# A change to a kernel

A Trainium2 kernel in raw Bass. Each change is traced through the code before it is run; then its result is given, and at the end why.

## The kernel

This version passes the check below.

~~~python
import concourse.bass as bass
from concourse import mybir
from contextlib import ExitStack
BATCH, DIM = 512, 128
TABLES = 26
FEATURES = TABLES + 1
P = 128
TILES = BATCH // P
HIDDEN1, HIDDEN2 = 512, 256
H1C, H2C = HIDDEN1 // P, HIDDEN2 // P
SLOTS = 34
STAT0, STAT = 2, 32
MOVING = 29
REPEATED = SLOTS - FEATURES
CLASS_FEATURE = list(range(FEATURES))
GROUPS = [list(range(s, min(s + 4, FEATURES))) for s in range(0, FEATURES, 4)]
RECTS = [(2, 27, 1, 5, False), (2, 19, 6, 8, False), (21, 8, 6, 8, True)]
PAIRS = FEATURES * (FEATURES - 1) // 2
PAIR_TILES = [(at, min(P, PAIRS - at)) for at in range(0, PAIRS, P)]
def pair_rows():
    rows = []
    for c0, nc_, k0, nk, _ in RECTS:
        for c in range(c0, c0 + nc_):
            for k in range(k0, k0 + nk):
                i, j = sorted((CLASS_FEATURE[c % FEATURES], CLASS_FEATURE[(c + k) % FEATURES]))
                rows.append(DIM + i * FEATURES - i * (i + 1) // 2 + j - i - 1)
    return rows
def dlrm_tower_kernel(nc, dense, ids, tables, w_dense, w_pairs, b1, w2, b2, w3, out):
    f32, i32 = mybir.dt.float32, mybir.dt.int32
    ALU, ACT = mybir.AluOpType, mybir.ActivationFunctionType
    with ExitStack() as ctx:
        def sb(name, shape, dt=f32):
            return ctx.enter_context(nc.sbuf_tensor(name, shape, dt))
        def ps(name, shape):
            return ctx.enter_context(nc.psum_tensor(name, shape, f32))
        def sem(name):
            return ctx.enter_context(nc.semaphore(name))
        ids_sb = sb("ids_sb", [P, TILES, TABLES], i32)
        rows = sb("rows", [P, TILES, FEATURES, DIM])
        feat = sb("feat", [DIM, TILES, P, SLOTS])
        gram = sb("gram", [P, 2, MOVING, STAT])
        pairs = sb("pairs", [P, 2, len(PAIR_TILES) * P])
        pairs_t = sb("pairs_t", [P, 2, len(PAIR_TILES), P])
        ident = sb("ident", [P, P])
        w1d = sb("w1d", [P, 2, HIDDEN1])
        w1x = sb("w1x", [P, HIDDEN1])
        w1p = sb("w1p", [P, len(PAIR_TILES), HIDDEN1])
        w2_sb = sb("w2_sb", [P, H1C, HIDDEN2])
        w3_sb = sb("w3_sb", [P, H2C])
        b1_sb = sb("b1_sb", [P, H1C])
        b2_sb = sb("b2_sb", [P, H2C])
        h1 = sb("h1", [P, 2, H1C, P])
        h2 = sb("h2", [P, 2, H2C, P])
        y_sb = sb("y_sb", [1, BATCH])
        rows_ps = ps("rows_ps", [P, 2, 4, P])
        gram_ps = ps("gram_ps", [P, P // 4, STAT])
        pairs_ps = ps("pairs_ps", [P, 4, P])
        h1_ps = ps("h1_ps", [P, H1C, P])
        h2_ps = ps("h2_ps", [P, H1C, P])
        y_ps = ps("y_ps", [P, 512])
        ids_in, dense_in, w1_in, w2_in = sem("ids_in"), sem("dense_in"), sem("w1_in"), sem("w2_in")
        gathered = [[sem(f"gathered_{t}_{g}") for g in range(len(GROUPS))] for t in range(TILES)]
        ident_zero, ident_ready = sem("ident_zero"), sem("ident_ready")
        w1x_ready = sem("w1x_ready")
        rows_turned, feat_ready = sem("rows_turned"), sem("feat_ready")
        gram_done, gram_ready, packed = sem("gram_done"), sem("gram_ready"), sem("packed")
        pairs_turned, pairs_ready = sem("pairs_turned"), sem("pairs_ready")
        h1_done, h1_ready, h2_done, h2_ready = sem("h1_done"), sem("h1_ready"), sem("h2_done"), sem("h2_ready")
        y_done, y_ready, stored = sem("y_done"), sem("y_ready"), sem("stored")
        NG = len(GROUPS)
        block = ctx.enter_context(nc.Block())
        @block.sync
        def _(sp):
            sp.dma_start(ids_sb[:, :, :], ids.rearrange("(t p) f -> p t f", p=P)).then_inc(ids_in, 16)
            sp.dma_start(rows[:, :, 0, :], dense.rearrange("(t p) d -> p t d", p=P)).then_inc(dense_in, 16)
            sp.dma_start(w1d[:, :, :], w_dense.rearrange("(s p) n -> p s n", p=P)).then_inc(w1_in, 16)
            for n, (at, count) in enumerate(PAIR_TILES):
                sp.dma_start(w1p[0:count, n, :], w_pairs[at:at + count, :]).then_inc(w1_in, 16)
            sp.dma_start(b1_sb[:, :], b1).then_inc(w1_in, 16)
            sp.dma_start(w2_sb[:, :, :], w2.rearrange("(c p) n -> p c n", p=P)).then_inc(w2_in, 16)
            sp.dma_start(b2_sb[:, :], b2).then_inc(w2_in, 16)
            sp.dma_start(w3_sb[:, :], w3).then_inc(w2_in, 16)
            sp.wait_ge(y_ready, TILES)
            sp.dma_start(out.rearrange("b o -> o b"), y_sb[:, :]).then_inc(stored, 16)
            sp.wait_ge(stored, 16)
        @block.gpsimd
        def _(pool):
            pool.wait_ge(ident_zero, 1)
            nc.gpsimd.affine_select(out=ident[:, :], in_=ident[:, :], compare_op=ALU.not_equal, fill=1.0, base=0,
                                    pattern=[[-1, P]], channel_multiplier=1).then_inc(ident_ready, 1)
            pool.wait_ge(ids_in, 16)
            for t in range(TILES):
                for g, group in enumerate(GROUPS):
                    for c in group:
                        f = CLASS_FEATURE[c]
                        if f == 0:
                            continue
                        nc.gpsimd.indirect_dma_start(
                            rows[:, t, c, :], None, tables[f - 1],
                            bass.IndirectOffsetOnAxis(ap=ids_sb[:, t, f - 1:f], axis=0),
                        ).then_inc(gathered[t][g], 16)
        @block.tensor
        def _(pe):
            def turn_rows(t):
                for g, group in enumerate(GROUPS):
                    n = t * NG + g
                    if n == 0:
                        pe.wait_ge(dense_in, 16)
                    pe.wait_ge(gathered[t][g], 16 * sum(CLASS_FEATURE[c] > 0 for c in group))
                    if n >= 2:
                        pe.wait_ge(feat_ready, n - 1)
                    for s, c in enumerate(group):
                        last = nc.tensor.transpose(rows_ps[:, n % 2, s, :], rows[:, t, c, :], ident[:, :])
                    last.then_inc(rows_turned, 1)
            def gram_products(t):
                pe.wait_ge(feat_ready, (t + 1) * NG)
                if t >= 1:
                    pe.wait_ge(gram_ready, t)
                for i in range(P // 4):
                    for j in range(4):
                        b = 32 * j + i
                        last = nc.tensor.matmul(gram_ps[32 * j:32 * j + STAT, i, 0:MOVING],
                                                feat[:, t, b, STAT0:STAT0 + STAT], feat[:, t, b, 0:MOVING],
                                                start=True, stop=True)
                last.then_inc(gram_done, 1)
            def tower(t):
                u = t % 2
                pe.wait_ge(packed, t + 1)
                if t >= 1:
                    pe.wait_ge(pairs_ready, t)
                for n, (at, count) in enumerate(PAIR_TILES):
                    last = nc.tensor.transpose(pairs_ps[0:count, n, :], pairs[:, u, at:at + count], ident[:, :])
                last.then_inc(pairs_turned, 1)
                if t == 0:
                    pe.wait_ge(w1_in, 16 * (2 + len(PAIR_TILES)))
                    pe.wait_ge(w1x_ready, 1)
                pe.wait_ge(pairs_ready, t + 1)
                if t >= 1:
                    pe.wait_ge(h1_ready, t)
                for m in range(H1C):
                    nc.tensor.matmul(h1_ps[:, m, :], w1x[:, m * P:(m + 1) * P], feat[:, t, :, 0],
                                     start=True, stop=False)
                    for n, (at, count) in enumerate(PAIR_TILES):
                        last = nc.tensor.matmul(h1_ps[:, m, :], w1p[0:count, n, m * P:(m + 1) * P],
                                                pairs_t[0:count, u, n, :], start=False,
                                                stop=n == len(PAIR_TILES) - 1)
                last.then_inc(h1_done, 1)
                if t == 0:
                    pe.wait_ge(w2_in, 48)
                pe.wait_ge(h1_ready, t + 1)
                if t >= 1:
                    pe.wait_ge(h2_ready, t)
                for m in range(H2C):
                    for k in range(H1C):
                        last = nc.tensor.matmul(h2_ps[:, m, :], w2_sb[:, k, m * P:(m + 1) * P], h1[:, u, k, :],
                                                start=k == 0, stop=k == H1C - 1)
                last.then_inc(h2_done, 1)
                pe.wait_ge(h2_ready, t + 1)
                if t >= 1:
                    pe.wait_ge(y_ready, t)
                for k in range(H2C):
                    last = nc.tensor.matmul(y_ps[0:1, 0:P], w3_sb[:, k:k + 1], h2[:, u, k, :],
                                            start=k == 0, stop=k == H2C - 1)
                last.then_inc(y_done, 1)
            pe.wait_ge(ident_ready, 1)
            for t in range(TILES):
                turn_rows(t)
                gram_products(t)
                tower(t)
        @block.scalar
        def _(act):
            for t in range(TILES):
                for g, group in enumerate(GROUPS):
                    n = t * NG + g
                    act.wait_ge(rows_turned, n + 1)
                    c0, k = group[0], len(group)
                    again = min(c0 + k, REPEATED) - c0
                    if again > 0:
                        nc.scalar.copy(feat[:, t, :, FEATURES + c0:FEATURES + c0 + again].rearrange("d b s -> d s b"),
                                       rows_ps[:, n % 2, 0:again, :])
                    nc.scalar.copy(feat[:, t, :, c0:c0 + k].rearrange("d b s -> d s b"),
                                   rows_ps[:, n % 2, 0:k, :]).then_inc(feat_ready, 1)
                act.wait_ge(h1_done, t + 1)
                for m in range(H1C):
                    last = nc.scalar.activation(h1[:, t % 2, m, :], h1_ps[:, m, :], ACT.Relu, bias=b1_sb[:, m:m + 1])
                last.then_inc(h1_ready, 1)
                act.wait_ge(h2_done, t + 1)
                if t == 0:
                    act.wait_ge(w2_in, 48)
                for m in range(H2C):
                    last = nc.scalar.activation(h2[:, t % 2, m, :], h2_ps[:, m, :], ACT.Relu, bias=b2_sb[:, m:m + 1])
                last.then_inc(h2_ready, 1)
                act.wait_ge(y_done, t + 1)
                nc.scalar.copy(y_sb[0:1, t * P:(t + 1) * P], y_ps[0:1, 0:P]).then_inc(y_ready, 1)
        @block.vector
        def _(dve):
            nc.vector.memset(ident[:, :], 0.0).then_inc(ident_zero, 1)
            dve.wait_ge(w1_in, 16 * (2 + len(PAIR_TILES)))
            nc.vector.tensor_tensor(w1x[:, :], w1d[:, 0, :], w1d[:, 1, :], ALU.add).then_inc(w1x_ready, 1)
            for t in range(TILES):
                u = t % 2
                dve.wait_ge(gram_done, t + 1)
                nc.vector.transpose(gram[:, u, :, :], gram_ps[:, :, 0:MOVING].rearrange("p i c -> p c i")
                                    ).then_inc(gram_ready, 1)
                dve.wait_ge(gram_ready, t + 1)
                if t >= 2:
                    dve.wait_ge(pairs_turned, t - 1)
                flat = gram[:, u, :, :].rearrange("p c r -> p (c r)")
                at = 0
                for c0, cols, k0, dists, mirrored in RECTS:
                    if mirrored:
                        first = STAT * (c0 + k0 - FEATURES) + c0 - STAT0
                    else:
                        first = STAT * c0 + c0 + k0 - STAT0
                    v = flat[:, 0:cols * dists]
                    src = bass.AP(v.tensor, v.offset + first, [list(v.ap[0]), [STAT + 1, cols], [STAT if mirrored else 1, dists]])
                    last = nc.vector.tensor_copy(
                        pairs[:, u, at:at + cols * dists].rearrange("p (c k) -> p c k", c=cols), src)
                    at += cols * dists
                last.then_inc(packed, 1)
                dve.wait_ge(pairs_turned, t + 1)
                for n, (at, count) in enumerate(PAIR_TILES):
                    last = nc.vector.tensor_copy(pairs_t[0:count, u, n, :], pairs_ps[0:count, n, :])
                last.then_inc(pairs_ready, 1)
def kernel(**inputs):
    import numpy as np
    import concourse.bacc as bacc
    from concourse import mybir as mb
    from concourse.bass_utils import run_bass_kernel_spmd
    nc = bacc.Bacc("TRN2", target_bir_lowering=False, num_devices=1)
    arrays = {}
    def given(name, a):
        a = np.ascontiguousarray(a)
        arrays[name] = a
        return nc.dram_tensor(name, a.shape, mb.dt.from_np(a.dtype), kind="ExternalInput").ap()
    w1 = np.asarray(inputs["W_top1"])
    args = [
        given("dense", inputs["r_dense_features"]),
        given("ids", inputs["ids"]),
        [given(f"tbl_{n}", inputs[f"tbl_{n}"]) for n in range(TABLES)],
        given("w_dense", np.concatenate([w1[:DIM], w1[DIM + PAIRS:]])),
        given("w_pairs", w1[pair_rows()]),
        given("b1", np.asarray(inputs["b_top1"]).reshape(H1C, P).T),
        given("w2", inputs["W_top2"]),
        given("b2", np.asarray(inputs["b_top2"]).reshape(H2C, P).T),
        given("w3", np.asarray(inputs["W_top3"]).reshape(H2C, P).T),
    ]
    out = nc.dram_tensor("out", (BATCH, 1), mb.dt.float32, kind="ExternalOutput").ap()
    dlrm_tower_kernel(nc, *args, out)
    done = run_bass_kernel_spmd(nc, [arrays], core_ids=[0])
    return done.results[0]["out"]
~~~

## The check

Each version is built for the chip and then run in the instruction-level simulator with its race detector on. The run must end, and the outputs must be finite and agree with the reference within bounds. A version can fail by a data race, a semaphore race, a deadlock, NaN or inf, wrong values, a read of memory that it has not written, or a refusal by the build. The simulator fills memory that was never written with NaN and refuses most reads of bytes that still belong to an earlier tile. The race detector takes semaphore waits and drains, with what follows from them, as order. Queue order serves between TensorE's matmuls and transposes, except in the row-tile case below; on another engine it does not order a compute instruction's write after an earlier compute instruction's read, whatever the distance. It also counts as data races, when nothing orders them, two engines on one PSUM bank and 32-partition quadrant, reads included; two matmuls from different row tiles of one tiling mode into one bank and quadrant; and two Pool instructions in which different Q7 cores both read or both write the same 16 partitions, the cores being counted from each operand's start partition. A wait on an engine's compute instruction covers its earlier compute instructions. Most reads of SBUF or PSUM bytes last written under another tensor's name are refused, padding included.

## Change 1, to the kernel above

~~~diff
--- before.py
+++ after.py
@@ -12,8 +12,16 @@
 STAT0, STAT = 2, 32
 MOVING = 29
 REPEATED = SLOTS - FEATURES
-CLASS_FEATURE = list(range(FEATURES))
-GROUPS = [list(range(s, min(s + 4, FEATURES))) for s in range(0, FEATURES, 4)]
+ROWS_OF = {5: 1000, 8: 1000, 11: 1000, 18: 1000, 24: 1000, 0: 1250, 2: 1250, 3: 1250}
+ONE_HOT = list(ROWS_OF)
+GATHERED = [n for n in range(TABLES) if n not in ONE_HOT]
+CHUNK = 125
+MOST_CHUNKS = max(ROWS_OF.values()) // CHUNK
+CLASS_FEATURE = [0] + [1 + n for n in ONE_HOT + GATHERED]
+GATHER0 = 1 + len(ONE_HOT)
+GROUPS = [list(range(c, min(c + 4, FEATURES))) for c in range(GATHER0, FEATURES, 4)]
+FILL = [GROUPS[0:2], GROUPS[2:3], GROUPS[3:4], GROUPS[4:]]
+HOT_RING = 6
 RECTS = [(2, 27, 1, 5, False), (2, 19, 6, 8, False), (21, 8, 6, 8, True)]
 PAIRS = FEATURES * (FEATURES - 1) // 2
 PAIR_TILES = [(at, min(P, PAIRS - at)) for at in range(0, PAIRS, P)]
@@ -25,8 +33,8 @@
                 i, j = sorted((CLASS_FEATURE[c % FEATURES], CLASS_FEATURE[(c + k) % FEATURES]))
                 rows.append(DIM + i * FEATURES - i * (i + 1) // 2 + j - i - 1)
     return rows
-def dlrm_tower_kernel(nc, dense, ids, tables, w_dense, w_pairs, b1, w2, b2, w3, out):
-    f32, i32 = mybir.dt.float32, mybir.dt.int32
+def dlrm_tower_kernel(nc, dense, ids, hot_ids, tables, w_dense, w_pairs, b1, w2, b2, w3, out):
+    f32, i32, f32r = mybir.dt.float32, mybir.dt.int32, mybir.dt.float32r
     ALU, ACT = mybir.AluOpType, mybir.ActivationFunctionType
     with ExitStack() as ctx:
         def sb(name, shape, dt=f32):
@@ -36,11 +44,19 @@
         def sem(name):
             return ctx.enter_context(nc.semaphore(name))
         ids_sb = sb("ids_sb", [P, TILES, TABLES], i32)
-        rows = sb("rows", [P, TILES, FEATURES, DIM])
-        feat = sb("feat", [DIM, TILES, P, SLOTS])
-        gram = sb("gram", [P, 2, MOVING, STAT])
-        pairs = sb("pairs", [P, 2, len(PAIR_TILES) * P])
-        pairs_t = sb("pairs_t", [P, 2, len(PAIR_TILES), P])
+        hot_ids_sb = sb("hot_ids_sb", [CHUNK, len(ONE_HOT), BATCH], i32)
+        table = sb("table", [CHUNK, 3, MOST_CHUNKS, DIM])
+        table_hi = sb("table_hi", [CHUNK, 2, MOST_CHUNKS, DIM], f32r)
+        table_lo = sb("table_lo", [CHUNK, 2, MOST_CHUNKS, DIM], f32r)
+        hot = sb("hot", [CHUNK, HOT_RING, BATCH], f32r)
+        row_no_int = sb("row_no_int", [CHUNK, 2, MOST_CHUNKS], i32)
+        row_no = sb("row_no", [CHUNK, 2, MOST_CHUNKS])
+        dense_sb = sb("dense_sb", [P, TILES, DIM])
+        rows = sb("rows", [P, 2, len(GATHERED), DIM])
+        feat = sb("feat", [DIM, BATCH, SLOTS])
+        gram = sb("gram", [P, MOVING, STAT])
+        pairs = sb("pairs", [P, PAIRS])
+        pairs_t = sb("pairs_t", [P, len(PAIR_TILES), P])
         ident = sb("ident", [P, P])
         w1d = sb("w1d", [P, 2, HIDDEN1])
         w1x = sb("w1x", [P, HIDDEN1])
@@ -49,30 +65,52 @@
         w3_sb = sb("w3_sb", [P, H2C])
         b1_sb = sb("b1_sb", [P, H1C])
         b2_sb = sb("b2_sb", [P, H2C])
-        h1 = sb("h1", [P, 2, H1C, P])
-        h2 = sb("h2", [P, 2, H2C, P])
+        h1 = sb("h1", [P, H1C, P])
+        h2 = sb("h2", [P, H2C, P])
         y_sb = sb("y_sb", [1, BATCH])
         rows_ps = ps("rows_ps", [P, 2, 4, P])
         gram_ps = ps("gram_ps", [P, P // 4, STAT])
         pairs_ps = ps("pairs_ps", [P, 4, P])
-        h1_ps = ps("h1_ps", [P, H1C, P])
-        h2_ps = ps("h2_ps", [P, H1C, P])
-        y_ps = ps("y_ps", [P, 512])
+        dense_ps = ps("dense_ps", [P, TILES, P])
+        h2_ps = ps("h2_ps", [P, H2C, 4 * P])
+        y_ps = h2_ps[0:1, 0, P:2 * P]
+        h1_ps = [dense_ps[:, 0, :], gram_ps[:, 0:4, :].rearrange("p a b -> p (a b)"),
+                 gram_ps[:, P // 8:P // 8 + 4, :].rearrange("p a b -> p (a b)"), pairs_ps[:, 0, :]]
+        hot_ps = [h2_ps[:, 1, :], pairs_ps[:, :, :].rearrange("p a b -> p (a b)")]
         ids_in, dense_in, w1_in, w2_in = sem("ids_in"), sem("dense_in"), sem("w1_in"), sem("w2_in")
+        hot_ids_in = [sem(f"hot_ids_in_{q}") for q in range(len(ONE_HOT))]
+        table_in = [sem(f"table_in_{q}") for q in range(len(ONE_HOT))]
         gathered = [[sem(f"gathered_{t}_{g}") for g in range(len(GROUPS))] for t in range(TILES)]
         ident_zero, ident_ready = sem("ident_zero"), sem("ident_ready")
+        row_no_int_ready, row_no_ready = sem("row_no_int_ready"), sem("row_no_ready")
+        hi_ready, lo_ready, hot_ready, hot_used = sem("hi_ready"), sem("lo_ready"), sem("hot_ready"), sem("hot_used")
+        dense_turned, hot_done, hot_feat_ready = sem("dense_turned"), sem("hot_done"), sem("hot_feat_ready")
         w1x_ready = sem("w1x_ready")
         rows_turned, feat_ready = sem("rows_turned"), sem("feat_ready")
         gram_done, gram_ready, packed = sem("gram_done"), sem("gram_ready"), sem("packed")
         pairs_turned, pairs_ready = sem("pairs_turned"), sem("pairs_ready")
-        h1_done, h1_ready, h2_done, h2_ready = sem("h1_done"), sem("h1_ready"), sem("h2_done"), sem("h2_ready")
+        h1_done, h1_even, h1_odd = sem("h1_done"), sem("h1_even"), sem("h1_odd")
+        h2_done, h2_even, h2_odd = sem("h2_done"), sem("h2_even"), sem("h2_odd")
         y_done, y_ready, stored = sem("y_done"), sem("y_ready"), sem("stored")
         NG = len(GROUPS)
+        def chunks(q):
+            return ROWS_OF[ONE_HOT[q]] // CHUNK
+        def chunks_before(q):
+            return sum(chunks(n) for n in range(q))
         block = ctx.enter_context(nc.Block())
         @block.sync
         def _(sp):
             sp.dma_start(ids_sb[:, :, :], ids.rearrange("(t p) f -> p t f", p=P)).then_inc(ids_in, 16)
-            sp.dma_start(rows[:, :, 0, :], dense.rearrange("(t p) d -> p t d", p=P)).then_inc(dense_in, 16)
+            def load_table(q):
+                rows_of = tables[ONE_HOT[q]].rearrange("(p k) d -> p k d", p=CHUNK)
+                for lo, hi in ((0, 112), (112, CHUNK)):
+                    sp.dma_start(table[lo:hi, q % 3, 0:chunks(q), :], rows_of[lo:hi]).then_inc(table_in[q], 16)
+                sp.dma_start(hot_ids_sb[:, q, :], hot_ids[q:q + 1, :].partition_broadcast(CHUNK)
+                             ).then_inc(hot_ids_in[q], 16)
+            load_table(0)
+            sp.dma_start(dense_sb[:, :, :], dense.rearrange("(t p) d -> p t d", p=P)).then_inc(dense_in, 16)
+            load_table(1)
+            load_table(2)
             sp.dma_start(w1d[:, :, :], w_dense.rearrange("(s p) n -> p s n", p=P)).then_inc(w1_in, 16)
             for n, (at, count) in enumerate(PAIR_TILES):
                 sp.dma_start(w1p[0:count, n, :], w_pairs[at:at + count, :]).then_inc(w1_in, 16)
@@ -80,148 +118,253 @@
             sp.dma_start(w2_sb[:, :, :], w2.rearrange("(c p) n -> p c n", p=P)).then_inc(w2_in, 16)
             sp.dma_start(b2_sb[:, :], b2).then_inc(w2_in, 16)
             sp.dma_start(w3_sb[:, :], w3).then_inc(w2_in, 16)
+            for q in range(3, len(ONE_HOT)):
+                sp.wait_ge(lo_ready, q - 2)
+                load_table(q)
             sp.wait_ge(y_ready, TILES)
             sp.dma_start(out.rearrange("b o -> o b"), y_sb[:, :]).then_inc(stored, 16)
             sp.wait_ge(stored, 16)
         @block.gpsimd
         def _(pool):
+            for n, k in enumerate((8, 10)):
+                last = nc.gpsimd.iota(row_no_int[:, n, 0:k], pattern=[[1, k]], base=0, channel_multiplier=k)
+            last.then_inc(row_no_int_ready, 1)
             pool.wait_ge(ident_zero, 1)
             nc.gpsimd.affine_select(out=ident[:, :], in_=ident[:, :], compare_op=ALU.not_equal, fill=1.0, base=0,
                                     pattern=[[-1, P]], channel_multiplier=1).then_inc(ident_ready, 1)
             pool.wait_ge(ids_in, 16)
             for t in range(TILES):
                 for g, group in enumerate(GROUPS):
+                    if t >= 2:
+                        pool.wait_ge(rows_turned, (t - 2) * NG + g + 1)
                     for c in group:
                         f = CLASS_FEATURE[c]
-                        if f == 0:
-                            continue
                         nc.gpsimd.indirect_dma_start(
-                            rows[:, t, c, :], None, tables[f - 1],
+                            rows[:, t % 2, c - GATHER0, :], None, tables[f - 1],
                             bass.IndirectOffsetOnAxis(ap=ids_sb[:, t, f - 1:f], axis=0),
                         ).then_inc(gathered[t][g], 16)
         @block.tensor
         def _(pe):
-            def turn_rows(t):
-                for g, group in enumerate(GROUPS):
+            def turn_dense():
+                pe.wait_ge(ident_ready, 1)
+                pe.wait_ge(dense_in, 16)
+                for t in range(TILES):
+                    last = nc.tensor.transpose(dense_ps[:, t, :], dense_sb[:, t, :], ident[:, :])
+                last.then_inc(dense_turned, 1)
+            def hot_products(q):
+                if q >= 2:
+                    pe.wait_ge(hot_feat_ready, q - 1)
+                pe.wait_ge(hi_ready, q + 1)
+                pe.wait_ge(lo_ready, q + 1)
+                for k in range(chunks(q)):
+                    n = chunks_before(q) + k
+                    pe.wait_ge(hot_ready, n + 1)
+                    nc.tensor.matmul(hot_ps[q % 2], table_hi[:, q % 2, k, :], hot[:, n % HOT_RING, :],
+                                     start=k == 0, stop=False)
+                    last = nc.tensor.matmul(hot_ps[q % 2], table_lo[:, q % 2, k, :], hot[:, n % HOT_RING, :],
+                                            start=False, stop=k == chunks(q) - 1)
+                    last.then_inc(hot_used, 1)
+            def turn_rows(t, groups):
+                for group in groups:
+                    g = GROUPS.index(group)
                     n = t * NG + g
-                    if n == 0:
-                        pe.wait_ge(dense_in, 16)
-                    pe.wait_ge(gathered[t][g], 16 * sum(CLASS_FEATURE[c] > 0 for c in group))
+                    pe.wait_ge(gathered[t][g], 16 * len(group))
                     if n >= 2:
                         pe.wait_ge(feat_ready, n - 1)
                     for s, c in enumerate(group):
-                        last = nc.tensor.transpose(rows_ps[:, n % 2, s, :], rows[:, t, c, :], ident[:, :])
+                        last = nc.tensor.transpose(rows_ps[:, n % 2, s, :], rows[:, t % 2, c - GATHER0, :], ident[:, :])
                     last.then_inc(rows_turned, 1)
             def gram_products(t):
                 pe.wait_ge(feat_ready, (t + 1) * NG)
+                if t == 0:
+                    pe.wait_ge(hot_feat_ready, 1 + len(ONE_HOT))
                 if t >= 1:
                     pe.wait_ge(gram_ready, t)
                 for i in range(P // 4):
                     for j in range(4):
-                        b = 32 * j + i
+                        b = t * P + 32 * j + i
                         last = nc.tensor.matmul(gram_ps[32 * j:32 * j + STAT, i, 0:MOVING],
-                                                feat[:, t, b, STAT0:STAT0 + STAT], feat[:, t, b, 0:MOVING],
+                                                feat[:, b, STAT0:STAT0 + STAT], feat[:, b, 0:MOVING],
                                                 start=True, stop=True)
                 last.then_inc(gram_done, 1)
-            def tower(t):
-                u = t % 2
+            def turn_pairs(t):
                 pe.wait_ge(packed, t + 1)
                 if t >= 1:
-                    pe.wait_ge(pairs_ready, t)
+                    pe.wait_ge(h1_odd, 2 * t)
                 for n, (at, count) in enumerate(PAIR_TILES):
-                    last = nc.tensor.transpose(pairs_ps[0:count, n, :], pairs[:, u, at:at + count], ident[:, :])
+                    last = nc.tensor.transpose(pairs_ps[0:count, n, :], pairs[:, at:at + count], ident[:, :])
                 last.then_inc(pairs_turned, 1)
+            def layer1_dense(t):
                 if t == 0:
                     pe.wait_ge(w1_in, 16 * (2 + len(PAIR_TILES)))
                     pe.wait_ge(w1x_ready, 1)
+                    pe.wait_ge(hot_feat_ready, 1)
+                pe.wait_ge(gram_ready, t + 1)
+                for m in range(H1C - 1):
+                    nc.tensor.matmul(h1_ps[m], w1x[:, m * P:(m + 1) * P], feat[:, t * P:(t + 1) * P, 0],
+                                     start=True, stop=False)
+            def layer1_pairs(t):
                 pe.wait_ge(pairs_ready, t + 1)
+                for m in range(H1C):
+                    if m == H1C - 1:
+                        nc.tensor.matmul(h1_ps[m], w1x[:, m * P:(m + 1) * P], feat[:, t * P:(t + 1) * P, 0],
+                                         start=True, stop=False)
+                    for n, (at, count) in enumerate(PAIR_TILES):
+                        last = nc.tensor.matmul(h1_ps[m], w1p[0:count, n, m * P:(m + 1) * P],
+                                                pairs_t[0:count, n, :], start=False,
+                                                stop=n == len(PAIR_TILES) - 1)
+                    last.then_inc(h1_done, 1)
+            def layer2(t):
+                if t == 0:
+                    pe.wait_ge(w2_in, 48)
                 if t >= 1:
-                    pe.wait_ge(h1_ready, t)
-                for m in range(H1C):
-                    nc.tensor.matmul(h1_ps[:, m, :], w1x[:, m * P:(m + 1) * P], feat[:, t, :, 0],
-                                     start=True, stop=False)
-                    for n, (at, count) in enumerate(PAIR_TILES):
-                        last = nc.tensor.matmul(h1_ps[:, m, :], w1p[0:count, n, m * P:(m + 1) * P],
-                                                pairs_t[0:count, u, n, :], start=False,
-                                                stop=n == len(PAIR_TILES) - 1)
-                last.then_inc(h1_done, 1)
-                if t == 0:
-                    pe.wait_ge(w2_in, 48)
-                pe.wait_ge(h1_ready, t + 1)
-                if t >= 1:
-                    pe.wait_ge(h2_ready, t)
-                for m in range(H2C):
-                    for k in range(H1C):
-                        last = nc.tensor.matmul(h2_ps[:, m, :], w2_sb[:, k, m * P:(m + 1) * P], h1[:, u, k, :],
+                    pe.wait_ge(h2_even, t)
+                    pe.wait_ge(h2_odd, t)
+                    pe.wait_ge(y_ready, t)
+                for k in range(H1C):
+                    pe.wait_ge(h1_odd if k % 2 else h1_even, 2 * t + k // 2 + 1)
+                    for m in range(H2C):
+                        last = nc.tensor.matmul(h2_ps[:, m, 0:P], w2_sb[:, k, m * P:(m + 1) * P], h1[:, k, :],
                                                 start=k == 0, stop=k == H1C - 1)
                 last.then_inc(h2_done, 1)
-                pe.wait_ge(h2_ready, t + 1)
-                if t >= 1:
-                    pe.wait_ge(y_ready, t)
+            def layer3(t):
                 for k in range(H2C):
-                    last = nc.tensor.matmul(y_ps[0:1, 0:P], w3_sb[:, k:k + 1], h2[:, u, k, :],
+                    pe.wait_ge(h2_odd if k % 2 else h2_even, t + 1)
+                    last = nc.tensor.matmul(y_ps, w3_sb[:, k:k + 1], h2[:, k, :],
                                             start=k == 0, stop=k == H2C - 1)
                 last.then_inc(y_done, 1)
-            pe.wait_ge(ident_ready, 1)
+            turn_dense()
+            for q in range(len(ONE_HOT)):
+                hot_products(q)
+                turn_rows(0, GROUPS[q - 1:q] if q >= 1 else [])
+            turn_rows(0, GROUPS[len(ONE_HOT) - 1:])
             for t in range(TILES):
-                turn_rows(t)
+                fill = FILL if t + 1 < TILES else [[]] * len(FILL)
                 gram_products(t)
-                tower(t)
+                turn_rows(t + 1, fill[0])
+                turn_pairs(t)
+                turn_rows(t + 1, fill[1])
+                layer1_dense(t)
+                layer1_pairs(t)
+                turn_rows(t + 1, fill[2])
+                layer2(t)
+                turn_rows(t + 1, fill[3])
+                layer3(t)
         @block.scalar
         def _(act):
-            for t in range(TILES):
-                for g, group in enumerate(GROUPS):
-                    n = t * NG + g
+            def split_hi(q):
+                act.wait_ge(table_in[q], 32)
+                if q >= 2:
+                    act.wait_ge(hot_used, chunks_before(q - 1))
+                    act.wait_ge(lo_ready, q - 1)
+                nc.scalar.copy(table_hi[:, q % 2, 0:chunks(q), :], table[:, q % 3, 0:chunks(q), :]
+                               ).then_inc(hi_ready, 1)
+            def keep_class(c, src):
+                if c < REPEATED:
+                    nc.scalar.copy(feat[:, :, FEATURES + c], src)
+                nc.scalar.copy(feat[:, :, c], src).then_inc(hot_feat_ready, 1)
+            def keep_rows(t, groups):
+                for group in groups:
+                    n = t * NG + GROUPS.index(group)
                     act.wait_ge(rows_turned, n + 1)
                     c0, k = group[0], len(group)
+                    own = feat[:, t * P:(t + 1) * P, :]
                     again = min(c0 + k, REPEATED) - c0
                     if again > 0:
-                        nc.scalar.copy(feat[:, t, :, FEATURES + c0:FEATURES + c0 + again].rearrange("d b s -> d s b"),
+                        nc.scalar.copy(own[:, :, FEATURES + c0:FEATURES + c0 + again].rearrange("d b s -> d s b"),
                                        rows_ps[:, n % 2, 0:again, :])
-                    nc.scalar.copy(feat[:, t, :, c0:c0 + k].rearrange("d b s -> d s b"),
+                    nc.scalar.copy(own[:, :, c0:c0 + k].rearrange("d b s -> d s b"),
                                    rows_ps[:, n % 2, 0:k, :]).then_inc(feat_ready, 1)
-                act.wait_ge(h1_done, t + 1)
-                for m in range(H1C):
-                    last = nc.scalar.activation(h1[:, t % 2, m, :], h1_ps[:, m, :], ACT.Relu, bias=b1_sb[:, m:m + 1])
-                last.then_inc(h1_ready, 1)
+            split_hi(0)
+            act.wait_ge(dense_turned, 1)
+            keep_class(0, dense_ps[:, :, :].rearrange("d t b -> d (t b)"))
+            split_hi(1)
+            for q in range(len(ONE_HOT)):
+                act.wait_ge(hot_used, chunks_before(q + 1))
+                keep_class(1 + q, hot_ps[q % 2])
+                if q + 2 < len(ONE_HOT):
+                    split_hi(q + 2)
+                keep_rows(0, GROUPS[q - 1:q] if q >= 1 else [])
+            keep_rows(0, GROUPS[len(ONE_HOT) - 1:])
+            for t in range(TILES):
+                fill = FILL if t + 1 < TILES else [[]] * len(FILL)
+                keep_rows(t + 1, fill[0])
+                keep_rows(t + 1, fill[1])
+                if t == 0:
+                    act.wait_ge(w1_in, 16 * (2 + len(PAIR_TILES)))
+                for m in range(0, H1C, 2):
+                    act.wait_ge(h1_done, H1C * t + m + 1)
+                    nc.scalar.activation(h1[:, m, :], h1_ps[m], ACT.Relu, bias=b1_sb[:, m:m + 1]
+                                         ).then_inc(h1_even, 1)
+                keep_rows(t + 1, fill[2])
                 act.wait_ge(h2_done, t + 1)
                 if t == 0:
                     act.wait_ge(w2_in, 48)
-                for m in range(H2C):
-                    last = nc.scalar.activation(h2[:, t % 2, m, :], h2_ps[:, m, :], ACT.Relu, bias=b2_sb[:, m:m + 1])
-                last.then_inc(h2_ready, 1)
+                nc.scalar.activation(h2[:, 0, :], h2_ps[:, 0, 0:P], ACT.Relu, bias=b2_sb[:, 0:1]).then_inc(h2_even, 1)
+                keep_rows(t + 1, fill[3])
                 act.wait_ge(y_done, t + 1)
-                nc.scalar.copy(y_sb[0:1, t * P:(t + 1) * P], y_ps[0:1, 0:P]).then_inc(y_ready, 1)
+                nc.scalar.copy(y_sb[0:1, t * P:(t + 1) * P], y_ps).then_inc(y_ready, 1)
         @block.vector
         def _(dve):
+            def split_lo(q):
+                dve.wait_ge(hi_ready, q + 1)
+                if q >= 2:
+                    dve.wait_ge(hot_used, chunks_before(q - 1))
+                nc.vector.tensor_tensor(table_lo[:, q % 2, 0:chunks(q), :], table[:, q % 3, 0:chunks(q), :],
+                                        table_hi[:, q % 2, 0:chunks(q), :], ALU.subtract).then_inc(lo_ready, 1)
+            def make_hot(q):
+                dve.wait_ge(hot_ids_in[q], 16)
+                for k in range(chunks(q)):
+                    n = chunks_before(q) + k
+                    if n >= HOT_RING:
+                        dve.wait_ge(hot_used, n - HOT_RING + 1)
+                    nc.vector.tensor_scalar(hot[:, n % HOT_RING, :], hot_ids_sb[:, q, :],
+                                            row_no[:, (8, 10).index(chunks(q)), k:k + 1], None, ALU.is_equal
+                                            ).then_inc(hot_ready, 1)
             nc.vector.memset(ident[:, :], 0.0).then_inc(ident_zero, 1)
+            dve.wait_ge(row_no_int_ready, 1)
+            for n, k in enumerate((8, 10)):
+                last = nc.vector.tensor_copy(row_no[:, n, 0:k], row_no_int[:, n, 0:k])
+            last.then_inc(row_no_ready, 1)
+            dve.wait_ge(row_no_ready, 1)
+            for q in range(len(ONE_HOT)):
+                split_lo(q)
+                make_hot(q)
             dve.wait_ge(w1_in, 16 * (2 + len(PAIR_TILES)))
             nc.vector.tensor_tensor(w1x[:, :], w1d[:, 0, :], w1d[:, 1, :], ALU.add).then_inc(w1x_ready, 1)
             for t in range(TILES):
-                u = t % 2
                 dve.wait_ge(gram_done, t + 1)
-                nc.vector.transpose(gram[:, u, :, :], gram_ps[:, :, 0:MOVING].rearrange("p i c -> p c i")
+                nc.vector.transpose(gram[:, :, :], gram_ps[:, :, 0:MOVING].rearrange("p i c -> p c i")
                                     ).then_inc(gram_ready, 1)
                 dve.wait_ge(gram_ready, t + 1)
-                if t >= 2:
-                    dve.wait_ge(pairs_turned, t - 1)
-                flat = gram[:, u, :, :].rearrange("p c r -> p (c r)")
+                if t >= 1:
+                    dve.wait_ge(pairs_turned, t)
                 at = 0
                 for c0, cols, k0, dists, mirrored in RECTS:
                     if mirrored:
                         first = STAT * (c0 + k0 - FEATURES) + c0 - STAT0
                     else:
                         first = STAT * c0 + c0 + k0 - STAT0
-                    v = flat[:, 0:cols * dists]
-                    src = bass.AP(v.tensor, v.offset + first, [list(v.ap[0]), [STAT + 1, cols], [STAT if mirrored else 1, dists]])
+                    v = gram[:, :, :]
+                    src = bass.AP(v.tensor, v.offset + first,
+                                  [list(v.ap[0]), [STAT + 1, cols], [STAT if mirrored else 1, dists]])
                     last = nc.vector.tensor_copy(
-                        pairs[:, u, at:at + cols * dists].rearrange("p (c k) -> p c k", c=cols), src)
+                        pairs[:, at:at + cols * dists].rearrange("p (c k) -> p c k", c=cols), src)
                     at += cols * dists
                 last.then_inc(packed, 1)
                 dve.wait_ge(pairs_turned, t + 1)
                 for n, (at, count) in enumerate(PAIR_TILES):
-                    last = nc.vector.tensor_copy(pairs_t[0:count, u, n, :], pairs_ps[0:count, n, :])
+                    last = nc.vector.tensor_copy(pairs_t[0:count, n, :], pairs_ps[0:count, n, :])
                 last.then_inc(pairs_ready, 1)
+                for m in range(1, H1C, 2):
+                    dve.wait_ge(h1_done, H1C * t + m + 1)
+                    nc.vector.tensor_scalar(h1[:, m, :], h1_ps[m], b1_sb[:, m:m + 1], 0.0, ALU.add, ALU.max
+                                            ).then_inc(h1_odd, 1)
+                if t == 0:
+                    dve.wait_ge(w2_in, 48)
+                dve.wait_ge(h2_done, t + 1)
+                nc.vector.tensor_scalar(h2[:, 1, :], h2_ps[:, 1, 0:P], b2_sb[:, 1:2], 0.0, ALU.add, ALU.max
+                                        ).then_inc(h2_odd, 1)
 def kernel(**inputs):
     import numpy as np
     import concourse.bacc as bacc
@@ -237,6 +380,7 @@
     args = [
         given("dense", inputs["r_dense_features"]),
         given("ids", inputs["ids"]),
+        given("hot_ids", np.asarray(inputs["ids"]).T[ONE_HOT]),
         [given(f"tbl_{n}", inputs[f"tbl_{n}"]) for n in range(TABLES)],
         given("w_dense", np.concatenate([w1[:DIM], w1[DIM + PAIRS:]])),
         given("w_pairs", w1[pair_rows()]),
~~~

### Trace

1. The diff, in order.
- Constants: 8 small tables in `ONE_HOT`, 18 in `GATHERED`, `CHUNK` 125, `GATHER0` 9, five `GROUPS`, `FILL`, `HOT_RING` 6; `CLASS_FEATURE` permuted.
- SBUF: new `hot_ids_sb`, `table`, `table_hi`, `table_lo`, `hot`, `row_no_int`, `row_no`, `dense_sb`; `rows` ringed by 2; `gram`, `pairs`, `pairs_t`, `h1`, `h2` lose their second buffer.
- PSUM: `dense_ps` and `h2_ps` new; `h1_ps`, `hot_ps` and `y_ps` are views of other tensors.
- Semaphores: per-table load semaphores, hi/lo/hot ones, even/odd ones for `h1` and `h2`.
- Sync loads tables; Pool adds two iotas and a gather wait; PE, ACT and DVE are rebuilt around one-hot products, with next-tile transposes interleaved.
- Host: `hot_ids` added.

2. Space. The large SBUF items per partition are `feat` 69632, `rows` 18432, `hot_ids_sb` 16384, `table` 15360, `hot` 12288, `table_hi` and `table_lo` 10240 each; with everything else the total is near 184000 bytes, against about 208 KiB usable. PSUM is `rows_ps` 2 banks, `gram_ps` 2, `pairs_ps` 1, `dense_ps` 1, `h2_ps` 2: exactly 8.

3. Index algebra. Groups are classes 9-12, 13-16, 17-20, 21-24, 25-26, so `c - GATHER0` runs 0..17 in an 18-wide `rows`. `REPEATED` is 7, so only classes 0..6 have copies at slots 27..33; all seven go through `keep_class`, and `again` is negative for every group. Slots 0..33 are therefore all written. `RECTS` give 135 + 152 + 64 = 351 = `PAIRS`, matching the narrowed `pairs`. `pair_rows` follows the permuted `CLASS_FEATURE`, so weights follow the order.

4. One-hot arithmetic. The table view `(p k) d` places row p*K+k at partition p, chunk k; iota gives `channel_multiplier=k` times p plus k, the same number. K is 8 or 10, and `(8, 10).index(chunks(q))` picks the right row. `table_hi` is a rounded float32r copy and `table_lo` the float32 difference, also rounded to float32r. Both multiply exact 0/1 values into an fp32 sum, so little precision is lost. Both matmul operands are float32r, and 512 output columns fill one bank. Actual table row counts are not printed, nor is the body of `partition_broadcast`; the printed constants are consistent.

5. Loads and rings. `table_in[q]` gets two increments of 16 and is awaited at 32, the full sum. Reloading slot q % 3 waits `lo_ready >= q - 2`, which is `split_lo(q-3)`; that waited on `hi_ready`, so ACT's read is covered too. `split_hi(2)` waits `hot_used >= chunks_before(1) = 8` and `lo_ready >= 1`: products 0 and the DVE read of `table_hi` slot 0 are over. `split_lo(2)` waits the same 8. `make_hot` at n = 6 waits `hot_used >= 1`, so ring entry 0 is free; the last n, 69 (5*8 + 3*10 = 70 chunks), waits 64, matching chunk 63. Each increment sits on the second matmul, which covers the first.

6. Is the wait in `hot_products` one short? `hot_feat_ready` counts `keep_class(0)` first, so `keep_class(1)` brings it to 2. `hot_products(2)` overwrites `hot_ps[0]`, which `keep_class(1)` reads, but waits only `hot_feat_ready >= 1`; the dense copy alone meets that. Taken alone, the wait does not protect the bank. The next line is `pe.wait_ge(hi_ready, q + 1)`, here 3. The third `hi_ready` increment is `split_hi(2)`, which ACT issues in iteration q = 0 after `keep_class(1)`. By the check's rule a wait on an engine's compute instruction covers its earlier compute instructions, so that read is covered. In general `split_hi(q)` follows `keep_class(q - 1)`, the reader of products q-2, up to q = 7. The short count is redundant.

7. Prologue progress. ACT runs `split_hi(0)`, the dense copy, `split_hi(1)`; PE's `turn_dense` waits only identity and load. DVE then makes lo 0, hot 0, lo 1. `split_hi(2)` needs `hot_used` 8, which needs the eight one-hots DVE has made, then it frees `split_lo(2)`. Row groups 0..4 of tile 0 are turned after products 1..5 and kept by ACT in the same iterations. Group 2 waits `feat_ready >= 1`, supplied in ACT iteration 1 before iteration 3 is needed. No cycle appears.

8. Gather ring. For t = 2, g = 0 Pool waits `rows_turned >= 1`; for t = 3, g = 4 it waits 10. Each names the transpose of the same slots two tiles earlier. PE waits the full 16 per gathered class. The two iotas write disjoint columns, all from partition 0, so each Q7 core keeps its own partitions.

9. Aliased banks. `h1_ps[0]` uses `dense_ps`; PE waits `hot_feat_ready >= 1`, after the dense copy. `h1_ps[1]` and `[2]` start at i = 0 and 16 of `gram_ps`; sixteen i's of 128 bytes fill a 2 KiB bank, so they lie in separate banks. Their start follows `gram_ready >= t + 1`, after DVE's transpose. `h1_ps[3]` starts after `pairs_ready >= t + 1`. The Trainium skill's PSUM page says a first matmul clears a whole bank per quadrant; the three early groups occupy three banks and the fourth starts alone in `pairs_ps`, so no open group is cleared. The `layer2` groups m = 0 and 1 are in different banks of `h2_ps`.

10. Concurrent access of those banks. When `h1_done` is 4t+1, ACT reads `dense_ps` while PE works in gram bank 0; at 4t+2 DVE reads gram bank 0 while PE uses bank 1; then ACT reads bank 1 while PE uses `pairs_ps`. Next tile's `gram_products` follows `layer2(t)`, which waited `h1_even` and `h1_odd` to 2t+2. `turn_pairs` also waits `h1_odd >= 2t`. `y_ps` shares bank 0 of `h2_ps`: `layer3` first waits `h2_even`, and `layer2(t+1)` waits `y_ready >= t + 1`. The handover of `hot_ps` to later users is covered by `hot_feat_ready >= 9` at the first gram.

11. Single buffers. For t = 1 the `gram` overwrite follows DVE's own wait `pairs_turned >= 1`, which PE posts only after `packed`, hence after the reads. `pairs` has the same wait. `pairs_t` follows DVE's wait `h1_done >= 4`. `h1` rewrites follow `h2_done` on both writers. `h2[:, 0]` follows ACT's `y_done >= t`; `h2[:, 1]` follows `h2_done >= t + 1`, whose PE instruction is later than `layer3(t-1)`, so it is covered.

12. Main-loop progress. At t = 0, n = 5 and 6 wait `feat_ready` 4 and 5; n = 7 waits 6, kept as group n = 5; n = 8 waits 7; n = 9 after `layer2` waits 8, which ACT posted for n = 7 before its h1 work. ACT consumes in the same order, and `gram_products(1)` waits 10, met by the keep before `y_done`. At t = 3 every fill is empty, and the last `y_ready` reaches 4 for the store. Bias readers wait `w1_in` 80 and `w2_in` 48, the full sums.

13. Weighing. No fault follows from the printed lines. The riskiest access is the overwrite of `hot_ps[q % 2]` behind a wait that counts one low; `pe.wait_ge(hi_ready, q + 1)` closes it. Residual doubt is the builder's handling of the broadcast view and the float32r operands. The forecast is a pass.

Verdict before the run: it passes the check (chance of passing: 82 in 100).

### Result

The version passed the check.

## Why change 1 passed

A near version failed with a data race:

~~~text
PsumBankConflict: PSUM bank conflict (core 0): Activation READ(h1_ps) and the earlier PE WRITE(h1_ps) both use PSUM bank 5, partitions 0-31, and nothing orders them: the earlier instruction is PE instruction #319 and engine Activation is only synchronized with PE instructions through #309.
Prior Instruction I-764 :  PE Matmult out=[dt.float32@h1_ps_set+384:[[512, 128], [1, 128]]] in=[dt.float32@pairs_t_set:[[384, 128], [1, 128]], dt.float32@w1p_set+384:[[1536, 128], [1, 128]]] start_tensor_calc=False stop_tensor_calc=False tile_size=(128, 128) tile_position=(0, 0) 
[cut]
~~~

From that version to this one (the hunks that bear on the fault; 7 others are left out):

~~~diff
--- before.py
+++ after.py
@@ -72,7 +72,9 @@
         gram_ps = ps("gram_ps", [P, P // 4, STAT])
         pairs_ps = ps("pairs_ps", [P, 4, P])
-        h1_ps = ps("h1_ps", [P, H1C, P])
+        dense_ps = ps("dense_ps", [P, TILES, P])
         h2_ps = ps("h2_ps", [P, H2C, 4 * P])
         y_ps = h2_ps[0:1, 0, P:2 * P]
+        h1_ps = [dense_ps[:, 0, :], gram_ps[:, 0:4, :].rearrange("p a b -> p (a b)"),
+                 gram_ps[:, P // 8:P // 8 + 4, :].rearrange("p a b -> p (a b)"), pairs_ps[:, 0, :]]
         hot_ps = [h2_ps[:, 1, :], pairs_ps[:, :, :].rearrange("p a b -> p (a b)")]
         ids_in, dense_in, w1_in, w2_in = sem("ids_in"), sem("dense_in"), sem("w1_in"), sem("w2_in")
@@ -189,22 +191,25 @@
                 pe.wait_ge(packed, t + 1)
                 if t >= 1:
-                    pe.wait_ge(pairs_ready, t)
+                    pe.wait_ge(h1_odd, 2 * t)
                 for n, (at, count) in enumerate(PAIR_TILES):
                     last = nc.tensor.transpose(pairs_ps[0:count, n, :], pairs[:, at:at + count], ident[:, :])
                 last.then_inc(pairs_turned, 1)
-            def layer1(t):
+            def layer1_dense(t):
                 if t == 0:
                     pe.wait_ge(w1_in, 16 * (2 + len(PAIR_TILES)))
                     pe.wait_ge(w1x_ready, 1)
                     pe.wait_ge(hot_feat_ready, 1)
+                pe.wait_ge(gram_ready, t + 1)
+                for m in range(H1C - 1):
+                    nc.tensor.matmul(h1_ps[m], w1x[:, m * P:(m + 1) * P], feat[:, t * P:(t + 1) * P, 0],
+                                     start=True, stop=False)
+            def layer1_pairs(t):
                 pe.wait_ge(pairs_ready, t + 1)
-                if t >= 1:
-                    pe.wait_ge(h1_even, 2 * t)
-                    pe.wait_ge(h1_odd, 2 * t)
                 for m in range(H1C):
-                    nc.tensor.matmul(h1_ps[:, m, :], w1x[:, m * P:(m + 1) * P], feat[:, t * P:(t + 1) * P, 0],
-                                     start=True, stop=False)
+                    if m == H1C - 1:
+                        nc.tensor.matmul(h1_ps[m], w1x[:, m * P:(m + 1) * P], feat[:, t * P:(t + 1) * P, 0],
+                                         start=True, stop=False)
                     for n, (at, count) in enumerate(PAIR_TILES):
-                        last = nc.tensor.matmul(h1_ps[:, m, :], w1p[0:count, n, m * P:(m + 1) * P],
+                        last = nc.tensor.matmul(h1_ps[m], w1p[0:count, n, m * P:(m + 1) * P],
                                                 pairs_t[0:count, n, :], start=False,
                                                 stop=n == len(PAIR_TILES) - 1)
@@ -288,5 +295,5 @@
                 for m in range(0, H1C, 2):
                     act.wait_ge(h1_done, H1C * t + m + 1)
-                    nc.scalar.activation(h1[:, m, :], h1_ps[:, m, :], ACT.Relu, bias=b1_sb[:, m:m + 1]
+                    nc.scalar.activation(h1[:, m, :], h1_ps[m], ACT.Relu, bias=b1_sb[:, m:m + 1]
                                          ).then_inc(h1_even, 1)
                 keep_rows(t + 1, fill[2])
@@ -354,6 +359,11 @@
                 for m in range(1, H1C, 2):
                     dve.wait_ge(h1_done, H1C * t + m + 1)
-                    nc.vector.tensor_scalar(h1[:, m, :], h1_ps[:, m, :], b1_sb[:, m:m + 1], 0.0, ALU.add, ALU.max
+                    nc.vector.tensor_scalar(h1[:, m, :], h1_ps[m], b1_sb[:, m:m + 1], 0.0, ALU.add, ALU.max
                                             ).then_inc(h1_odd, 1)
+                if t == 0:
+                    dve.wait_ge(w2_in, 48)
+                dve.wait_ge(h2_done, t + 1)
+                nc.vector.tensor_scalar(h2[:, 1, :], h2_ps[:, 1, 0:P], b2_sb[:, 1:2], 0.0, ALU.add, ALU.max
+                                        ).then_inc(h2_odd, 1)
 def kernel(**inputs):
     import numpy as np
~~~

The easiest place to break is the layer-1 accumulator, because `h1_done` is now raised once per `m`: ACT and DVE evacuate column block `m` while PE still computes later blocks. The rule is in the check text and the Trainium skill's PSUM page: two engines must not touch one PSUM bank and 32-partition quadrant unordered, disjoint columns included.

The near version kept `ps("h1_ps", [P, H1C, P])`: 4 × 128 × 4 bytes, exactly one bank. The message has PE writing `h1_ps_set+384` (`m` = 3, first pair tile, since `w1p_set+384` is `n` = 0) against an ACT read with ACT synchronized only through PE #309. Eight matmuls for `m` = 1 and 2 plus the dense one of `m` = 3 put #319 ten after the end of `m` = 0, so the reader is likely ACT's `m` = 0 activation; its line is cut.

Here `h1_ps` is a list of four views in four banks: `dense_ps`, the two halves of `gram_ps`, and `pairs_ps`. The borrowed banks are free in time through `pe.wait_ge(hot_feat_ready, 1)` for `dense_ps`, `pe.wait_ge(gram_ready, t + 1)` and `pe.wait_ge(pairs_ready, t + 1)`, and `h1_odd` guards `pairs_ps` afterwards. The first kernel also held `h1_ps` in one bank, but raised `h1_done` once after all `m`, and PE waited on `h1_ready` before its next matmul.

On a chip. No chip run of this version is shown, and a pass in the simulator leaves that open.

The trace in hindsight. The forecast was right. Steps 9 and 10 decided it: they put the four layer-1 blocks in separate banks and followed each read against PE's next bank, which is the kind of pair the near run reports. Step 1 is wrong to call `h2_ps` new: the first kernel already has it, and this version reshapes it. Recounted: 183900 SBUF bytes, 8 PSUM banks, 351 pairs, 70 chunks, `w1_in` 80. Step 13 ranked `hot_ps` as the riskiest access; step 6's closing through `hi_ready` holds, though the near run shows the layer-1 banks were the nearer danger. Step 4 rested on unprinted table sizes and on the body of `partition_broadcast`; the pass settles those for the simulator, and the float32r operands and precision as well.

To carry over. When a completion semaphore is split so that readers start on one block while TensorE fills the next, check that the blocks lie in different PSUM banks, and that any bank borrowed for this is already released by its former reader.
